# A change to a kernel

A Trainium2 kernel in raw Bass. Each change is traced through the code before it is run; then its result is given, and at the end why.

## The inputs

From the reference program:

~~~python
kernel_name = 'mk_decoder_preln_d2_seqx_r4_d5b6ad'
~~~

The reference program's inputs, by name, type and shape:

~~~text
x: float32 [4, 512, 256]
ctx_512: float32 [4, 1024, 128]
L0_attn_Wq: float32 [256, 256]
L0_attn_bq: float32 [256]
L0_attn_Wk: float32 [256, 256]
L0_attn_bk: float32 [256]
L0_attn_Wv: float32 [256, 256]
L0_attn_bv: float32 [256]
L0_xattn_Wk: float32 [256, 256]
L0_xattn_bk: float32 [256]
L0_xattn_Wq: float32 [256, 256]
L0_xattn_bq: float32 [256]
L0_xattn_Wv: float32 [256, 256]
L0_xattn_bv: float32 [256]
L0_xattn_Wck: float32 [128, 256]
L0_xattn_bck: float32 [256]
L0_xattn_Wcq: float32 [256, 256]
L0_xattn_bcq: float32 [256]
L0_xattn_Wcv: float32 [128, 256]
L0_xattn_bcv: float32 [256]
L0_xattn_Wp: float32 [256, 256]
L0_xattn_bp: float32 [256]
L0_ffn_weight: float32 [256, 256]
L0_ffn_bias: float32 [256]
L1_attn_W_qkv: float32 [256, 768]
L1_attn_b_qkv: float32 [768]
L1_attn_W_out: float32 [256, 256]
L1_attn_b_out: float32 [256]
L1_attn_w_sur: float32 [256]
L1_attn_b_sur: float32 []
L1_attn_threshold: float32 []
L1_xattn_ln1_g: float32 [256]
L1_xattn_ln1_b: float32 [256]
L1_xattn_ln2_g: float32 [256]
L1_xattn_ln2_b: float32 [256]
L1_xattn_a1_wq: float32 [16, 256, 32]
L1_xattn_a1_wk: float32 [16, 256, 32]
L1_xattn_a1_wv: float32 [16, 256, 32]
L1_xattn_a1_li1_w: float32 [512, 256]
L1_xattn_a1_li1_b: float32 [256]
L1_xattn_a1_lnx_g: float32 [256]
L1_xattn_a1_lnx_b: float32 [256]
L1_xattn_a1_lny_g: float32 [256]
L1_xattn_a1_lny_b: float32 [256]
L1_xattn_a1_ln3_g: float32 [256]
L1_xattn_a1_ln3_b: float32 [256]
L1_xattn_a1_li2_w: float32 [256, 1024]
L1_xattn_a1_li2_b: float32 [1024]
L1_xattn_a1_li3_w: float32 [1024, 256]
L1_xattn_a1_li3_b: float32 [256]
L1_xattn_a2_wq: float32 [16, 256, 32]
L1_xattn_a2_wk: float32 [16, 128, 32]
L1_xattn_a2_wv: float32 [16, 128, 32]
L1_xattn_a2_li1_w: float32 [512, 256]
L1_xattn_a2_li1_b: float32 [256]
L1_xattn_a2_lnx_g: float32 [256]
L1_xattn_a2_lnx_b: float32 [256]
L1_xattn_a2_lny_g: float32 [128]
L1_xattn_a2_lny_b: float32 [128]
L1_xattn_a2_ln3_g: float32 [256]
L1_xattn_a2_ln3_b: float32 [256]
L1_xattn_a2_li2_w: float32 [256, 1024]
L1_xattn_a2_li2_b: float32 [1024]
L1_xattn_a2_li3_w: float32 [1024, 256]
L1_xattn_a2_li3_b: float32 [256]
L1_ffn_Wg: float32 [256, 8]
L1_ffn_bg: float32 [8]
L1_ffn_W1: float32 [8, 256, 1024]
L1_ffn_b1: float32 [8, 1024]
L1_ffn_W2: float32 [8, 1024, 256]
L1_ffn_b2: float32 [8, 256]
~~~

## The kernel

This version passes the check below. Parts that the changes do not touch are left out, as marked.

~~~python
from contextlib import ExitStack, contextmanager
import concourse.bass as bass
from concourse import mybir
F32 = mybir.dt.float32
BF16 = mybir.dt.bfloat16
U32 = mybir.dt.uint32
ALU = mybir.AluOpType
ACT = mybir.ActivationFunctionType
AX = mybir.AxisListType
P = 128
B, T, C = 4, 512, 256
TC, CC = 1024, 128
QT, KT, CT = T // P, C // P, TC // P
H, J = 16, 4
HG, W = H // J, 32
D16 = C // H
BANK = 512
EPS = 1e-5
# ... lines 19 to 24 left out
def build(nc, dram, out):
    ctx = ExitStack()
    with ctx:
        ctx.enter_context(nc.allow_non_contiguous_dma(reason="bias vectors to columns, once"))
        psum = ctx.enter_context(nc.psum_tensor("psum", [P, 8, BANK], F32))
        x5 = nc.dram_tensor("x_after_layers", [B, P, QT, C], F32, kind="Internal").ap()
        ident = ctx.enter_context(nc.sbuf_tensor("ident", [P, P], F32))
        nhalf = ctx.enter_context(nc.sbuf_tensor("nhalf", [P, QT * QT], F32))
        b1c = ctx.enter_context(nc.sbuf_tensor("b1c", [P, NE, FT], F32))
# ... lines 34 to 40 left out
def stage(nc, tag, *names):
    with ExitStack() as s:
        sems = [s.enter_context(nc.semaphore(f"{tag}_{n}")) for n in names]
        with nc.Block() as block:
            yield (block, *sems)
        nums = sorted(x.num for x in sems)
        while nums:
            n = next((i for i, v in enumerate(nums) if v != nums[0] + i), len(nums))
            nc.all_engine_barrier(sems_to_clear=range(nums[0], nums[0] + n))
            nums = nums[n:]
def chained(eng, sem):
    count = [0]
    def then(ins):
        count[0] += 1
        ins.then_inc(sem, 1)
        eng.wait_ge(sem, count[0])
    return then
def norm_stats(nc, tag, src, stats, mv, rstd, eps_var, nhalf, n, sems):
    chain, var_ready, rstd_ready = sems
    def on_vector(dve, then, i=0, src=src, row=None):
# ... lines 61 to 78 left out
def decoder_layers(nc, es, dram, x5, psum, ident, nhalf, b1c):
    def sb(name, shape, dt=F32):
        return es.enter_context(nc.sbuf_tensor(name, shape, dt))
# ... lines 82 to 89 left out
    wBck = sb("wBck", [P, 1, 2 * C])
    wBv, wBcv = sb("wBv", [P, KT, C]), sb("wBcv", [P, 1, C])
    wBp = sb("wBp", [P, HG, C])
    colB, colQK = sb("colB", [P, 2, HG]), sb("colQK", [P, 4, HG])
# ... lines 94 to 102 left out
    R = {n: rows[:, i, :] for i, n in enumerate(
# ... lines 104 to 107 left out
    Ccol, at, column_of = {}, 0, {}
# ... lines 109 to 124 left out
    xh = x_pair[:, 0:2, :].rearrange("p a (b n) -> p (a b) n", n=C)
    xT = x_pair[:, 2:4, :]
    cT, cnT = c_pair[:, 0:1, :], c_pair[:, 1:2, :]
    yT = sb("yT", [P, HG, T])
    stack = sb("stack", [P, 16384], BF16)
# ... lines 130 to 136 left out
    stats, mv = sb("stats", [P, CT, 6]), sb("mv", [P, CT, 2])
    eps_var, rstd = sb("eps_var", [P, CT]), sb("rstd", [P, CT])
    small, inverse = sb("small", [P, 32]), sb("inverse", [P, QT * J])
    yT2 = yT[:, KT:2 * KT, :]
    work = stack[:, :].bitcast(F32)
    hT = work[:, 0:FT * T].rearrange("p (f n) -> p f n", f=FT)
    V = vbig[:, 0:QT * H * W].rearrange("p (k n) -> p k n", k=QT)
    Vc = vbig[:, :].rearrange("p (k n) -> p k n", k=CT)
# ... lines 145 to 150 stand in the diff
    def load_qkv(eng, i):
        if i == 0:
            for m, n in enumerate("qkv"):
                eng.dma_start(wA[:, :, m * C:(m + 1) * C],
                              dram[f"L0_attn_W{n}"].rearrange("(k p) n -> p k n", p=P)).then_inc(slot_loaded[i], 16)
            return
        for w, n in ((w1q, "wq"), (w1k, "wk"), (w1v, "wv")) if i == 1 else ((w2q, "wq"),):
# ... lines 158 to 164 left out
    context = prob[:, 0, :, :].rearrange("p a (t n) -> p (a t) n", n=CC)
    normed_context = prob[:, 1, :, :].rearrange("p a (t n) -> p (a t) n", n=CC)
    def load_context(eng, which):
        eng.dma_start(context[:, :, :], dram["ctx_512"][which].rearrange("o (t p) c -> p (o t) c", p=P)).then_inc(rows_in, 16)
# ... lines 169 to 180 left out
        then(dve.tensor_reduce(amax, s3, AX.X, ALU.max, apply_absolute_value=True))
# ... lines 182 to 198 left out
    amax, scale, rscale = (ob[:, i * 32:(i + 1) * 32] for i in range(3))
# ... lines 200 to 203 left out
    n_late = [0]
    with stage(nc, "start", "blanked", "cleared", "shaped", "zeroed", "linear_in", "small_in", "small_turned", "columns",
# ... lines 206 to 208 left out
        heads = [(w, dram[f"L0_xattn_{n}"].rearrange("(k p) n -> p k n", p=P), raw)
                 for w, n, raw in zip((wBq, wBk, wBcq, wBck), ("Wq", "Wk", "Wcq", "Wck"), unpadded)]
        n_small = len(column_of) + 7
        early_rows, late_rows = list(R.items())[:4], list(R.items())[4:]
        @block.sync
        def _(sp):
# ... lines 215 to 220 stand in the diff
            for w, source, raw in heads:
                sp.dma_start(raw[:, 0:w.shape[1], :], source).then_inc(raw_in, 16)
            late(wBv[:, :, :], dram["L0_xattn_Wv"].rearrange("(k p) n -> p k n", p=P))
            late(wBcv[:, :, :], dram["L0_xattn_Wcv"].rearrange("(k p) n -> p k n", p=P))
            sp.wait_ge(zeroed, 2)
            for dst, n in ((wBp, "L0_xattn_Wp"), (wDo, "L1_attn_W_out")):
# ... lines 227 to 239 left out
        def _(act):
# ... lines 241 to 243 left out
            for i, n in enumerate(("bv", "bcv", "bq", "bk", "bcq", "bck")):
                at_ = n_cols + i * HG
                places = yT[at_:at_ + HG, 0, 0:P].rearrange("g (j w) -> g j w", w=W)
                act.dma_start(places[:, :, 0:D16] if i < 2 else places[:, :, D16:W],
                              dram[f"L0_xattn_{n}"].rearrange("(g j d) -> g j d", j=J, d=D16)).then_inc(small_in, 16)
# ... lines 249 to 252 left out
            act.wait_ge(raw_in, 16 * len(heads))
# ... lines 254 to 258 left out
            for n, dst in late_rows:
                act.dma_start(dst, spread(dram[n])).then_inc(loads, 16)
# ... lines 261 to 264 left out
            act.copy(colQK[:, :, :].rearrange("p i g -> p (i g)"), psum[:, KT, n_cols + 2 * HG:n_rows]).then_inc(columns, 1)
# ... lines 266 to 324 left out
    def keep_running(pe, times, bank, at=3 * P):
        for _ in range(times):
            pe.matmul(psum[:, bank, at:at + P], ident[:, :], ident[:, :], start=True, stop=True, skip_group_check=True)
    def norm(tag, src, dst=None, turns=(), gain=None, n=QT, width=C, also=None, first=None, more=(), idle=(0, 0),
             beside=None):
        kts = width // P
        passes = [(src, dst, gain)] + list(more)
        jobs, before, loading = first or ((), None, None)
        names = ("dc", "var_ready", "rstd_ready", "normed", "turned", "raw_turned", "summed", "made",
                 "prepared", "pc", "beside_summed")
        with stage(nc, tag, *names) as (block, dc, var_ready, rstd_ready, normed, turned, raw_turned,
# ... lines 336 to 340 left out
                def _(sp):
                    loading(sp)
            @block.gpsimd
            def _(pool):
                if before is not None:
                    before(pool, chained(pool, pc))
                    pool.sem_inc(prepared, 1)
                for i in range(len(passes)):
                    on_pool(pool, i)
            @block.vector
            def _(dve):
# ... lines 352 to 361 left out
                for i, (src_, dst_, gain_) in enumerate(passes):
# ... lines 363 to 367 left out
                    for t in range(n):
                        ins = dve.tensor_scalar(dst_[:, t, :], src_[:, t, :], mv[:, t, 0:1], rstd[:, t:t + 1],
# ... lines 370 to 428 left out
    def products(tag, jobs, before=None, start_wait=None, storing=None):
        on = {"act": [j for j in jobs if j[0] == "act"], "dve": [j for j in jobs if j[0] == "dve"]}
# ... lines 431 to 454 left out
            def _(act):
                evacuate(act, "act")
            @block.vector
            def _(dve):
                if before is not None:
                    dve.wait_ge(prepared, 1)
                evacuate(dve, "dve")
            @block.gpsimd
            def _(pool):
                if before is not None:
                    before(pool, chained(pool, pc))
                    pool.sem_inc(prepared, 1)
            if storing is not None:
                @block.sync
                def _(sp):
                    for t in range(QT):
                        sp.wait_ge(dve_free, t + 1)
                        storing(sp, t).then_inc(stored, 16)
                    sp.wait_ge(stored, 16 * QT)
# ... lines 474 to 507 left out
        kts, halves, scale = n_keys // P, n_keys // BANK, W ** -0.5
# ... lines 509 to 553 left out
        before = list(range(n_before))
# ... lines 555 to 822 left out
    def narrow_heads(tag, q, k, v, V, n_keys, QTg, KTg, MQ, MK, causal=False, add=None, ready=0):
        (wq, bq, srcQ), (wk, bk, srcK), wv = q, k, v
        kts, halves, scale = n_keys // P, n_keys // BANK, D16 ** -0.5
# ... lines 826 to 872 left out
        before = list(range(n_before))
# ... lines 874 to 898 left out
        with stage(nc, tag, "projected", "taken", "split_by_pool", "stored", "placed_a", "placed_b", "measured", "freed",
# ... lines 900 to 1045 left out
            def _(act):
# ... lines 1047 to 1052 left out
                for i, (kind, g, h) in enumerate(jobs):
# ... lines 1054 to 1064 left out
                    bias = (bq if kind == "q" else bk)[:, g:g + 1]
# ... lines 1066 to 1074 left out
                for n, (g, kt) in enumerate(steps):
                    q0 = first_query(kt)
                    for p in range(2):
# ... lines 1078 to 1081 left out
                        act.activation(prob[:, i % 4, :, q0:T], psum[:, 2 * p:2 * p + 2, q0:T], ACT.Exp,
                                       scale=scale).then_inc(exped, 1)
# ... lines 1084 to 1102 left out
            def _(dve):
# ... lines 1104 to 1130 left out
                dve.memset(V[:, :, :].rearrange("p t (h w) -> p (t h) w", w=W)[:, :, D16:W], 1.0).then_inc(pads_one, 1)
# ... lines 1132 to 1152 left out
    def invert(dve, g, gathered, inverted):
        dve.wait_ge(gathered, g + 1)
        dve.reciprocal(inverse[:, :], psum[:, 6 + g % 2, 0:QT * J]).then_inc(inverted, 1)
# ... lines 1156 to 1164 left out
    def divide(dve, then, g, spread_in, divided, g0=0, add=None):
        bank = psum[:, 6 + g % 2, :]
        dve.wait_ge(spread_in, g + 1)
        if add is None:
            dve.tensor_tensor(yT[:, g0 + g, :], ob[:, :], bank, ALU.mult).then_inc(divided, 1)
        else:
            then(dve.tensor_tensor(ob[:, :], ob[:, :], bank, ALU.mult))
            dve.scalar_tensor_tensor(yT[:, g0 + g, :], ob[:, :], add[:, g0 + g:g0 + g + 1],
                                     yT[:, g0 + g, :], ALU.add, ALU.add).then_inc(divided, 1)
        dve.wait_ge(divided, g + 1)
    e = Shared()
    e.Ccol, e.R, e.ROWS, e.V, e.Vc, e.add_rows, e.amax = \
        Ccol, R, ROWS, V, Vc, add_rows, amax
    e.whole_heads, e.stack, e.colQK, e.nhalf, e.minus_one = whole_heads, stack, colQK, nhalf, minus_one
    e.keep_running = keep_running
    e.narrow_heads, e.avg, e.bA, e.bD, e.cT, e.cnT, e.colB = \
        narrow_heads, avg, bA, bD, cT, cnT, colB
    e.dram, e.hT, e.ident, e.into_rows, e.load_qkv = \
        dram, hT, ident, into_rows, load_qkv
# ... lines 1184 to 1189 stand in the diff
        load_kv, kv_loaded, a2_stored, a2_terms, a2_keys, a2_values
    e.parts2, e.prob, e.products, e.psum,  e.quantise, e.stats, e.hide_below = \
        parts2, prob, products, psum, quantise, stats, hide_below
    e.q_stack, e.rs, e.rscale, e.scal, e.scale, e.slot_loaded, e.sm, e.small = \
        q_stack, rs, rscale, scal, scale, slot_loaded, sm, small
    e.vbig, e.w1k, e.w1q, e.w1v, e.w2k = \
        vbig, w1k, w1q, w1v, w2k
    e.w2q, e.w2v, e.wA, e.wBck, e.wBcq, e.wBcv, e.wBk = \
# ... lines 1198 to 1200 left out
    e.w_li2, e.w_li3, e.w_sur, e.work, e.x, e.x5, e.xT = \
        w_li2, w_li3, w_sur, work, x, x5, xT
    e.xa, e.xh, e.xo, e.yT, e.yT2 = \
# ... lines 1204 to 1206 left out
    e.loads, e.n_late = loads, n_late[0]
    e.x_pair, e.c_all, e.vbig_all, e.prob_all, e.parts_all = x_pair, c_all, vbig_all, prob_all, parts_all
    with nc.Fori(0, B, hint_back_edge=True) as b:
        batch(e, b)
    with stage(nc, "after", "unused") as (block, _u):
        @block.sync
# ... lines 1213 to 1226 stand in the diff
                 [(xT, Ccol[a1 + "lnx_g"], Ccol[a1 + "lnx_b"]), (yT2, Ccol[a1 + "lny_g"], Ccol[a1 + "lny_b"])])
    work, stack = e.work, e.stack
    e.whole_heads("e1", (e.w1q, xT), (e.w1k, yT2), e.w1v, e.V, T,
                  work[:, 0:2048].rearrange("p (g n) -> p g n", g=HG), work[:, 2048:4096].rearrange("p (g n) -> p g n", g=HG),
                  stack[:, 8192:12288].rearrange("p (s j n) -> p s j n", s=2, j=J),
                  stack[:, 12288:16384].rearrange("p (s j n) -> p s j n", s=2, j=J),
# ... lines 1233 to 1243 left out
    mlp_unit(e, 2, xa, storing=lambda sp, t: sp.dma_start(x5[:, t, :], xa[:, t, :]), following=following)
# ... lines 1245 to 1249 left out
def twice_normed(e, first, gain, turns):
    nc, psum, ident, x, xh, xa = e.nc, e.psum, e.ident, e.x, e.xh, e.xa
    stats, mv, eps_var, rstd = e.stats, e.mv, e.eps_var, e.rstd
    jobs, row, _none = first
    N = 2 * P
    HALVES = ((0, 1), (2, 3))
    with stage(nc, "Do", "prepared", "joined", "added", "dc", "var_ready", "rstd_ready", "normed", "turned") as (
            block, prepared, joined, added, dc, var_ready, rstd_ready, normed, turned):
        @block.tensor
        def _(pe):
# ... lines 1260 to 1263 left out
            for h in range(2):
                e.keep_running(pe, (24, 14)[h], 3)
                pe.wait_ge(normed, 2 * h + 2)
# ... lines 1267 to 1273 left out
        def _(act):
            for h in range(2):
                act.wait_ge(turned, h + 1)
                for target, g, b_ in turns:
                    for k in range(KT):
                        act.activation(target[:, k, h * N:(h + 1) * N], psum[:, h, k * N:(k + 1) * N], ACT.Identity,
                                       bias=b_[:, k:k + 1], scale=g[:, k:k + 1])
        @block.gpsimd
        def _(pool):
            for t in range(QT):
                pool.tensor_tensor(x[:, t, :], x[:, t, :], row, ALU.add).then_inc(prepared, 1)
            for h in range(2):
                s = slice(2 * h, 2 * h + 2)
                for i in range(2):
                    pool.wait_ge(var_ready, 2 * h + i + 1)
                    pool.tensor_tensor(rstd[:, s], eps_var[:, s], e.nhalf[:, 0:2], ALU.pow).then_inc(rstd_ready, 1)
        @block.vector
        def _(dve):
            then = chained(dve, dc)
            def join(t):
                dve.wait_ge(joined, t + 1)
                dve.wait_ge(prepared, t + 1)
                jobs[t][1](dve, psum[:, 4 + t, 0:C]).then_inc(added, 1)
                dve.wait_ge(added, t + 1)
                return dve.bn_stats(stats[:, t, :], x[:, t, :])
            def variance(h, factor, shift):
                for t in HALVES[h]:
                    last = dve.bn_aggr(mv[:, t, :], stats[:, t, :])
                then(last)
                s = slice(2 * h, 2 * h + 2)
                dve.tensor_scalar(eps_var[:, s], mv[:, s, 1], factor, shift, ALU.mult, ALU.add).then_inc(var_ready, 1)
            def both_norms(h):
# ... lines 1306 to 1309 left out
                dve.wait_ge(rstd_ready, 2 * h + 1)
# ... lines 1311 to 1318 left out
            def normalise(h):
                dve.wait_ge(rstd_ready, 2 * h + 2)
                for t in HALVES[h]:
                    dve.tensor_scalar(xh[:, t, :], xa[:, t, :], mv[:, t, 0:1], rstd[:, t:t + 1],
                                      ALU.subtract, ALU.mult).then_inc(normed, 1)
# ... lines 1324 to 1333 left out
def mlp_unit(e, i, target, storing=None, then_norms=None, following=None):
    nc, psum, ident, R, Ccol = e.nc, e.psum, e.ident, e.R, e.Ccol
    a = f"L1_xattn_a{i}_"
    w_li1, xo, xa, xh, xT, hT, yT = e.w_li1[i - 1], e.xo, e.xa, e.xh, e.xT, e.hT, e.yT
    stats, mv, eps_var, rstd = e.stats, e.mv, e.eps_var, e.rstd
    ln3_g, ln3_b, li2_b = Ccol[a + "ln3_g"], Ccol[a + "ln3_b"], Ccol[a + "li2_b"]
    N = 2 * P
    HALVES = ((0, 1), (2, 3))
# ... lines 1342 to 1344 left out
    FALL = (2, 3, 4, 5)
# ... lines 1346 to 1352 left out
    with stage(nc, f"u{i}", "prepared", "joined", "added", "dc", "var_ready", "rstd_ready", "normed", "turned", "xT_in",
# ... lines 1354 to 1357 left out
        def _(sp):
            if i == 2:
                load_mlp(e, sp, 2)
            else:
                sp.dma_start(e.work[:, 4096:8192], e.a2_keys).then_inc(keys_in, 16)
                sp.dma_start(e.vbig[:, :], e.a2_values).then_inc(stored, 16)
                for g in range(1, HG):
                    sp.wait_ge(split, g)
                    sp.dma_start(e.a2_terms[g - 1].rearrange("i p n -> p i n"), terms[:, g - 1, :, :]).then_inc(stored, 16)
                sp.wait_ge(stored, 16 * HG)
            if storing is not None:
                e.load_context(sp, following)
                sp.wait_ge(spare, 2)
# ... lines 1371 to 1378 stand in the diff
                for k in range(HG):
                    if k == HG - 1:
                        pe.wait_ge(yT_in, t + 1)
                    last = pe.matmul(psum[:, t, 0:C], yT[:, k, t * P:(t + 1) * P], w_li1[:, k, :],
                                     start=(k == 0), stop=(k == HG - 1))
                last.then_inc(joined, 1)
            def turn(h, round_, bank):
                pe.wait_ge(normed, QT * round_ + 2 * h + 2)
# ... lines 1387 to 1391 left out
            def rise(h, f):
                m = h * FT + f
                if m in (2, 3):
                    pe.wait_ge(added, m - 1)
# ... lines 1396 to 1418 left out
            pe.wait_ge(added, QT)
# ... lines 1420 to 1432 left out
        def _(act):
            act.preload_act_table_set("gelu_and_others")
            def take(h, round_, bank):
                act.wait_ge(turned, 2 * round_ + h + 1)
                g, b_ = outs[round_]
                for k in range(KT):
                    act.activation(xT[:, k, queries(h)], psum[:, bank, k * N:(k + 1) * N], ACT.Identity,
                                   bias=b_[:, k:k + 1], scale=g[:, k:k + 1]).then_inc(xT_in, 1)
# ... lines 1441 to 1444 left out
            for m in range(2 * FT):
# ... lines 1446 to 1451 left out
                act.activation(hT[:, f, queries(h)], psum[:, RISE[m % 4], 0:N], ACT.Gelu,
                               bias=li2_b[:, f:f + 1]).then_inc(acted, 1)
# ... lines 1454 to 1457 left out
        def _(pool):
# ... lines 1459 to 1467 left out
            for h in range(2):
                pool.wait_ge(normed, 2 * h + 2)
                for n, part in enumerate(parts):
                    for t in HALVES[h]:
                        p_ = part[:, t, :] if len(part.shape) == 3 else part
                        ins = pool.tensor_tensor(xo[:, t, :], xo[:, t, :], p_, ALU.add)
                    then(ins)
                pool.sem_inc(spare, 1)
            if i == 1:
                for g in range(1, HG):
                    pool.wait_ge(rounded, g)
                    pool.tensor_tensor(terms[:, g - 1, 1, :], keys[:, g, :], terms[:, g - 1, 0, :],
                                       ALU.subtract).then_inc(split, 1)
# ... lines 1481 to 1485 left out
        def _(dve):
            then = chained(dve, dc)
            def join(t):
                dve.wait_ge(joined, t + 1)
                dve.wait_ge(prepared, t + 1)
                dve.tensor_tensor(xo[:, t, :], psum[:, t, 0:C], xo[:, t, :], ALU.add).then_inc(added, 1)
                dve.wait_ge(added, t + 1)
                return dve.bn_stats(stats[:, t, :], xo[:, t, :])
            def variance(h):
                for t in HALVES[h]:
                    last = dve.bn_aggr(mv[:, t, :], stats[:, t, :])
                then(last)
                s = slice(2 * h, 2 * h + 2)
                dve.tensor_scalar(eps_var[:, s], mv[:, s, 1], EPS, None, ALU.add).then_inc(var_ready, 1)
            def normalise(n, h, src):
                dve.wait_ge(rstd_ready, n)
                for t in HALVES[h]:
                    dve.tensor_scalar(xh[:, t, :], src[:, t, :], mv[:, t, 0:1], rstd[:, t:t + 1],
                                      ALU.subtract, ALU.mult).then_inc(normed, 1)
            for t in range(QT):
                part = slice(t * P, (t + 1) * P)
                dve.reciprocal(e.rs[:, part], psum[:, 7, part]).then_inc(inverted, 1)
# ... lines 1508 to 1517 left out
            for h in range(2):
                dve.wait_ge(spare, h + 1)
                for t in HALVES[h]:
                    dve.wait_ge(fallen, t + 1)
                    ins = dve.tensor_tensor(target[:, t, :], psum[:, FALL[t], 0:C], xo[:, t, :], ALU.add)
                    ins.then_inc(done, 1)
# ... lines 1524 to 1530 left out
                dve.wait_ge(rstd_ready, 3 + 2 * h)
# ... lines 1532 to 1534 left out
                for t in HALVES[h]:
                    last = dve.scalar_tensor_tensor(xa[:, t, :], xa[:, t, :], rstd[:, t:t + 1], bias_row, ALU.mult, ALU.add)
                then(last)
                for t in HALVES[h]:
                    last = dve.bn_stats(stats[:, t, :], xa[:, t, :])
                then(last)
# ... lines 1541 to 1550 stand in the diff
    mv = e.scr[:, 32:32 + 2 * QT].rearrange("p (t s) -> p t s", s=2)
# ... lines 1552 to 1560 stand in the diff
            for t in range(CT):
                last = pe.transpose(psum[:, 6 + t // 4, t % 4 * P:(t % 4 + 1) * P], context[:, t, :], ident[:, :])
            last.then_inc(raw_turned, 1)
            e.keep_running(pe, 2, 5)
            for h in range(2):
                pe.wait_ge(normed, 2 * h + 2)
# ... lines 1567 to 1571 left out
            pe.wait_ge(e.slot_loaded[0], 48)
            for i, (t, n0, n) in enumerate(parts):
                if i >= 4:
                    pe.wait_ge(taken, i - 3)
                pe.wait_ge(xT_in, t // 2 + 1)
                for k in range(KT):
# ... lines 1578 to 1598 stand in the diff
                s = slice(2 * h, 2 * h + 2)
                pool.wait_ge(var_ready, h + 1)
                pool.tensor_tensor(rstd[:, s], eps_var[:, s], e.nhalf[:, 0:2], ALU.pow).then_inc(rstd_ready, 1)
            pool.wait_ge(var_ready, 3)
            pool.tensor_tensor(e.rstd[:, 0:CT], e.eps_var[:, 0:CT], e.nhalf[:, 0:CT], ALU.pow).then_inc(rstd_ready, 1)
        @block.vector
        def _(dve):
            then = chained(dve, dc)
            def variance(h):
                for t in HALVES[h]:
                    last = dve.bn_stats(stats[:, t, :], x[:, t, :])
                then(last)
                for t in HALVES[h]:
                    last = dve.bn_aggr(mv[:, t, :], stats[:, t, :])
                then(last)
                s = slice(2 * h, 2 * h + 2)
                dve.tensor_scalar(eps_var[:, s], mv[:, s, 1], EPS, None, ALU.add).then_inc(var_ready, 1)
            def normalise(h):
                dve.wait_ge(rstd_ready, h + 1)
                for t in HALVES[h]:
                    dve.tensor_scalar(xh[:, t, :], x[:, t, :], mv[:, t, 0:1], rstd[:, t:t + 1],
                                      ALU.subtract, ALU.mult).then_inc(normed, 1)
            def take(i):
                t, n0, n = parts[i]
                dve.wait_ge(summed, i + 1)
                dve.tensor_tensor(qkv[:, t, n0:n0 + n], psum[:, 2 + i % 4, 0:n], e.bA[:, n0:n0 + n], ALU.add).then_inc(taken, 1)
            def normalise_context(t):
# ... lines 1626 to 1632 stand in the diff
            normalise(0)
            normalise(1)
            for t in range(CT):
                last = dve.bn_stats(e.stats[:, t, :], context[:, t, :])
            then(last)
            for t in range(CT):
                last = dve.bn_aggr(e.mv[:, t, :], e.stats[:, t, :])
            then(last)
            dve.tensor_scalar(e.eps_var[:, 0:CT], e.mv[:, 0:CT, 1], EPS, None, ALU.add).then_inc(var_ready, 1)
            for i in range(len(parts)):
                take(i)
                if i >= 1 and i < 5:
# ... lines 1645 to 1653 stand in the diff
    qAT, kAT = qkT[:, 0:KT, :], qkT[:, KT:2 * KT, :]
    klT = e.work[:, 2048:2048 + KT * L].rearrange("p (k n) -> p k n", k=KT)
    k2T = e.work[:, 2304:2304 + QT * L].rearrange("p (t n) -> p t n", t=QT)
# ... lines 1657 to 1675 stand in the diff
        def _(sp):
            sp.wait_ge(e.loads, 16 * e.n_late)
            e.load_kv(sp)
# ... lines 1679 to 1794 stand in the diff
                   stack[:, 12288:16384].rearrange("p (s j n) -> p s j n", s=2, j=J), causal=True)
# ... lines 1796 to 1802 stand in the diff
    e.norm("Bo", x, xh, first=first)
    sc = [e.vbig[:, i * QT * C:(i + 1) * QT * C].rearrange("p (t n) -> p t n", t=QT) for i in range(3)]
    keys = e.work[:, 4096:8192].rearrange("p (g n) -> p g n", g=HG)
    values = e.work[:, 0:4096].rearrange("p (t n) -> p t n", t=CT)
    jobs = [("k", g, h) for g in range(HG) for h in range(2)] + [("v", t, 0) for t in range(CT)]
    with stage(nc, "Cq", "dc", "quant", "turned", "projected", "taken") as (
            block, dc, quant, turned, projected, taken):
        @block.sync
        def _(sp):
            sp.wait_ge(taken, 2 * HG)
            sp.dma_start(e.a2_keys, e.work[:, 4096:8192]).then_inc(e.a2_stored, 16)
            sp.wait_ge(taken, len(jobs))
            sp.dma_start(e.a2_values, e.work[:, 0:4096]).then_inc(e.a2_stored, 16)
        @block.vector
        def _(dve):
            then = chained(dve, dc)
            e.quantise(dve, then, xh[:, :, :], QT, *sc, e.amax, e.scale, e.rscale)
            dve.sem_inc(quant, 1)
# ... lines 1821 to 1839 left out
        def _(act):
            for i, (kind, g, h) in enumerate(jobs):
                act.wait_ge(projected, i + 1)
                bank = psum[:, 2 + i % 4, :]
                if kind == "v":
                    act.copy(values[:, g, :], bank).then_inc(taken, 1)
                    continue
                act.copy(keys[:, g, h * BANK:(h + 1) * BANK], bank).then_inc(taken, 1)
# ... lines 1848 to 1850 left out
def hyperbolic_attention(e, first):
    nc, psum, x, V, ident, xo, xT = e.nc, e.psum, e.x, e.V, e.ident, e.xo, e.xT
# ... lines 1853 to 1968 left out
        def _(sp):
            e.load_qkv(sp, 1)
# ... lines 1971 to 2188 left out
NTL, TL = B * T * 2 // 256 + NE - 1, 256
def mixture(nc, es, dram, x5, out, psum, ident, nhalf, b1c):
    def sb(name, shape, dt=F32):
        return es.enter_context(nc.sbuf_tensor(name, shape, dt))
    NT = B * QT
# ... lines 2194 to 2219 left out
    stats, mv = sb("mstats", [P, NT, 6]), sb("mmv", [P, NT, 2])
    eps_var, rstd = sb("mev", [P, NT]), sb("mrstd", [P, NT])
# ... lines 2222 to 2236 left out
        def _(sp):
            for b in range(B):
                sp.dma_start(xs[:, b * QT:(b + 1) * QT, :], x5[b]).then_inc(batch_in[b], 16)
            sp.dma_start(wg[:, :, :], dram["L1_ffn_Wg"].rearrange("(k p) n -> p k n", p=P)).then_inc(in_, 16)
            sp.dma_start(bg[:, :], dram["L1_ffn_bg"].partition_broadcast(P)).then_inc(in_, 16)
            sp.dma_start(b2s[:, :], dram["L1_ffn_b2"]).then_inc(in_, 16)
            sp.wait_ge(in_, 16 * 3)
# ... lines 2244 to 2276 left out
            def normalise(b):
                dve.wait_ge(rstd_ready, b + 1)
                for t in range(b * QT, (b + 1) * QT):
                    dve.tensor_scalar(xn[0][:, t, 0:C], xs[:, t, :], mv[:, t, 0:1], rstd[:, t:t + 1],
                                      ALU.subtract, ALU.mult).then_inc(normed, 1)
# ... lines 2282 to 2398 left out
        def _(act):
            act.wait_ge(ready, 1)
            act.activation(ex[:, :, :], lg[:, :, :], ACT.Exp).then_inc(exped, 1)
            for i in range(4):
                act.wait_ge(turned, i + 1)
                act.copy(combT[:, i * T:(i + 1) * T], psum[0:NE, i, :]).then_inc(exped, 1)
# ... lines 2405 to 2423 left out
        def _(pool):
            pool.wait_ge(placed, 1)
            pool.wait_ge(cleared, n_cleared)
            for t in range(NT):
                for i in range(2):
                    pool.indirect_dma_start(out=x_sorted[:, :], out_offset=bass.IndirectOffsetOnAxis(
                        ap=pos[:, i, t:t + 1], axis=0), in_=xn[i][:, t, :], in_offset=None).then_inc(sent, 16)
# ... lines 2431 to 2470 left out
        def _(pool):
            for t in range(NTL):
                for a in range(halves):
                    pool.wait_ge(yready, halves * t + a + 1)
                    pool.indirect_dma_start(out=y_rows[:, :], out_offset=bass.IndirectOffsetOnAxis(
                        ap=xg[:, t % XS, a, C + 1:C + 2].bitcast(U32), axis=0), in_=yg[:, t % 2, a, :],
                        in_offset=None).then_inc(y_out[t % 2], 16)
# ... lines 2478 to 2574 left out
~~~

## The check

Each version is built for the chip and then run in the instruction-level simulator with its race detector on. The run must end, and the outputs must be finite and agree with the reference within bounds. A version can fail by a data race, a semaphore race, a deadlock, NaN or inf, wrong values, a read of memory that it has not written, or a refusal by the build. The simulator fills memory that was never written with NaN and refuses most reads of bytes that still belong to an earlier tile.

## Change 1, to the kernel above

~~~diff
--- before.py
+++ after.py
@@ -145,6 +145,7 @@
     pm = xh[:, :, :].rearrange("p a (b n) -> p a b n", b=2)
     loads = es.enter_context(nc.semaphore("params_loaded"))
     rows_in = es.enter_context(nc.semaphore("rows_in"))
+    rows_out = es.enter_context(nc.semaphore("rows_out"))
     slot_loaded = [es.enter_context(nc.semaphore(f"slot_loaded{i}")) for i in range(3)]
     kv_loaded, a2_stored = (es.enter_context(nc.semaphore(n)) for n in ("kv_loaded", "a2_stored"))
     mlp_loaded = es.enter_context(nc.semaphore("mlp_loaded"))
@@ -215,6 +216,7 @@
             def late(dst, src):
                 sp.dma_start(dst, src).then_inc(loads, 16)
                 n_late[0] += 1
+            sp.sem_inc(rows_out, 16 * QT)
             sp.dma_start(xa[:, 0:KT, :], dram["L0_ffn_weight"].rearrange("(k p) n -> p k n", p=P)).then_inc(linear_in, 16)
             load_x(sp, slice(0, 1))
             load_qkv(sp, 0)
@@ -1184,6 +1186,7 @@
     e.mlp_loaded, e.nc, e.norm, e.ob, e.gather_sums, e.invert, e.spread_inverses, e.divide, e.identb = \
         mlp_loaded, nc, norm, ob, gather_sums, invert, spread_inverses, divide, identb
     e.mv, e.eps_var, e.rstd = mv, eps_var, rstd
+    e.rows_out = rows_out
     e.rows_in, e.load_x, e.load_context, e.context, e.normed_context, e.scr = \
         rows_in, load_x, load_context, context, normed_context, scr
     e.load_kv, e.kv_loaded, e.a2_stored, e.a2_terms, e.a2_keys, e.a2_values = \
@@ -1213,14 +1216,15 @@
         def _(sp):
             sp.wait_ge(slot_loaded[0], 48)
             sp.wait_ge(rows_in, 32)
+            sp.wait_ge(rows_out, 16 * QT)
 def batch(e, b):
     nc, dram, psum, R, Ccol, ident = e.nc, e.dram, e.psum, e.R, e.Ccol, e.ident
     x, xh, xa, xo, xT, yT2, yT = e.x, e.xh, e.xa, e.xo, e.xT, e.yT2, e.yT
     one = bass.ds(b, 1)
     following = bass.ds((b + 1) & (B - 1), 1)
     a2 = "L1_xattn_a2_"
-    beginning(e, (Ccol[a2 + "lny_g"], Ccol[a2 + "lny_b"]))
-    landmark_attention(e)
+    beginning(e)
+    landmark_attention(e, (Ccol[a2 + "lny_g"], Ccol[a2 + "lny_b"]))
     last_products = hyperbolic_attention(e, fp6_linear(e, standard_attention(e)))
     a1 = "L1_xattn_a1_"
     twice_normed(e, last_products, (R["L1_xattn_ln1_g"], R["L1_xattn_ln1_b"]),
@@ -1371,8 +1375,7 @@
                 e.load_x(sp, following)
                 for t in range(QT):
                     sp.wait_ge(done, t + 1)
-                    storing(sp, t).then_inc(stored, 16)
-                sp.wait_ge(stored, 16 * QT)
+                    storing(sp, t).then_inc(e.rows_out, 16)
         @block.tensor
         def _(pe):
             def join(t):
@@ -1541,10 +1544,10 @@
                 variance(h)
                 normalise(4 + 2 * h, h, xa)
     clear(nc, e.mlp_loaded)
-def beginning(e, affine):
+def beginning(e):
     nc, psum, ident, x, xh, xT = e.nc, e.psum, e.ident, e.x, e.xh, e.xT
     qkv = e.vbig[:, 0:QT * 3 * C].rearrange("p (t n) -> p t n", t=QT)
-    context, cn, cT, cnT = e.context, e.normed_context, e.cT, e.cnT
+    context, cn, cT = e.context, e.normed_context, e.cT
     N = 2 * P
     HALVES = ((0, 1), (2, 3))
     stats = e.scr[:, 0:6 * QT].rearrange("p (t s) -> p t s", s=6)
@@ -1552,9 +1555,12 @@
     eps_var, rstd = e.scr[:, 48:48 + QT], e.scr[:, 64:64 + QT]
     parts = [(t, n0, n) for t in range(QT) for n0, n in ((0, 2 * C), (2 * C, C))]
     with stage(nc, "front", "dc", "var_ready", "rstd_ready", "normed", "turned", "xT_in", "summed", "taken",
-               "raw_turned", "raw_in", "cn_made", "cn_turned") as (
+               "raw_turned") as (
             block, dc, var_ready, rstd_ready, normed, turned, xT_in, summed, taken,
-            raw_turned, raw_in, cn_made, cn_turned):
+            raw_turned):
+        @block.sync
+        def _(sp):
+            sp.wait_ge(e.rows_out, 16 * QT)
         @block.tensor
         def _(pe):
             pe.wait_ge(e.rows_in, 32)
@@ -1578,21 +1584,14 @@
                     last = pe.matmul(psum[:, 2 + i % 4, 0:n], xT[:, k, t * P:(t + 1) * P], e.wA[:, k, n0:n0 + n],
                                      start=(k == 0), stop=(k == KT - 1))
                 last.then_inc(summed, 1)
-            pe.wait_ge(raw_in, 1)
-            pe.wait_ge(cn_made, CT)
-            for t in range(CT):
-                last = pe.transpose(psum[:, 6 + t // 4, t % 4 * P:(t % 4 + 1) * P], cn[:, t, :], ident[:, :])
-            last.then_inc(cn_turned, 1)
+            e.keep_running(pe, 4, 1)
         @block.scalar
         def _(act):
             act.wait_ge(raw_turned, 1)
-            act.copy(cT.rearrange("p k (a n) -> p (k a) n", n=BANK), psum[:, 6:8, :]).then_inc(raw_in, 1)
+            act.copy(cT.rearrange("p k (a n) -> p (k a) n", n=BANK), psum[:, 6:8, :])
             for h in range(2):
                 act.wait_ge(turned, h + 1)
                 act.copy(xT[:, :, h * N:(h + 1) * N], psum[:, h, :].rearrange("p (k n) -> p k n", k=KT)).then_inc(xT_in, 1)
-            act.wait_ge(cn_turned, 1)
-            act.activation(cnT.rearrange("p k (a n) -> p (k a) n", n=BANK), psum[:, 6:8, :], ACT.Identity,
-                           bias=affine[1][:, 0:1], scale=affine[0][:, 0:1])
         @block.gpsimd
         def _(pool):
             for h in range(2):
@@ -1626,7 +1625,7 @@
                 if t == 0:
                     dve.wait_ge(rstd_ready, 3)
                 dve.tensor_scalar(cn[:, t, :], context[:, t, :], e.mv[:, t, 0:1], e.rstd[:, t:t + 1],
-                                  ALU.subtract, ALU.mult).then_inc(cn_made, 1)
+                                  ALU.subtract, ALU.mult)
             dve.wait_ge(e.rows_in, 32)
             variance(0)
             variance(1)
@@ -1645,9 +1644,10 @@
                     normalise_context(2 * i - 2)
                     normalise_context(2 * i - 1)
     nc.all_engine_barrier(sems_to_clear=range(e.rows_in.num, e.slot_loaded[0].num + 1))
-def landmark_attention(e):
-    nc, psum, x, ident = e.nc, e.psum, e.x, e.ident
+def landmark_attention(e, affine):
+    nc, psum, x, xh, xT, ident = e.nc, e.psum, e.x, e.xh, e.xT, e.ident
     L = 64
+    N = 2 * P
     qkv = e.vbig[:, 0:QT * 3 * C].rearrange("p (t n) -> p t n", t=QT)
     k3 = e.yT[:, 0:2, :].rearrange("p a (t n) -> p (a t) n", n=C)
     qkT = e.work[:, 0:4 * T].rearrange("p (a n) -> p a n", a=4)
@@ -1657,19 +1657,23 @@
     mid = e.work[0:L, 2560:2560 + C]
     k1T = e.work[0:L, 3072:3072 + T]
     mxq, sums = e.small[:, 0:8], e.small[:, 8:16]
+    stats, mv, eps_var, rstd = e.stats, e.mv, e.eps_var, e.rstd
     context_keys = e.context_keys
     parts_of_keys = [(g, h) for g in range(HG) for h in range(TC // BANK)]
-    BY_DVE = range(2, 6)
+    KEY_BANK = (0, 1, 2, 3, 4, 5, 6, 1)
     HALVES = ((0, 1), (2, 3))
+    late_values = [CT - 4 + i for i in range(4)]
     def key_part(i):
         g, h = parts_of_keys[i]
         return context_keys[:, g, h * BANK:(h + 1) * BANK]
     def key_bias(i):
         g = parts_of_keys[i][0]
         return e.colQK[:, 3, g:g + 1]
-    with stage(nc, "Asm", "keyed", "keys_by_act", "keys_by_dve", "maxed", "exped", "dc", "soft", "turned", "copied", "lm", "lm_in", "k2",
-               "k2_in", "k1_in", "md", "md_in", "fin") as (
-            block, keyed, keys_by_act, keys_by_dve, maxed, exped, dc, soft, turned, copied, lm, lm_in, k2, k2_in, k1_in, md, md_in, fin):
+    with stage(nc, "Asm", "keyed", "keys_by_act", "keys_by_dve", "maxed", "exped", "dc", "soft", "turned", "copied", "lm", "lm_in",
+               "k2", "k2_in", "k1", "k1_in", "md", "md_in", "fin", "added", "var_ready", "rstd_ready", "normed", "x_turned",
+               "cn_turned", "valued") as (
+            block, keyed, keys_by_act, keys_by_dve, maxed, exped, dc, soft, turned, copied, lm, lm_in,
+            k2, k2_in, k1, k1_in, md, md_in, fin, added, var_ready, rstd_ready, normed, x_turned, cn_turned, valued):
         def half(t, i):
             return qkv[:, t, i * C:(i + 1) * C]
         @block.sync
@@ -1679,116 +1683,178 @@
         @block.vector
         def _(dve):
             then = chained(dve, dc)
-            for t in range(QT):
-                ins = dve.tensor_reduce(mxq[:, 2 * t:2 * t + 2],
-                                        qkv[:, t, 0:2 * C].rearrange("p (i n) -> p i n", i=2), AX.X, ALU.max,
-                                        negate=True)
-            ins.then_inc(maxed, 1)
-            for i in BY_DVE:
+            def take_key(i):
                 dve.wait_ge(keyed, i + 1)
-                dve.tensor_scalar(key_part(i), psum[:, i, :], key_bias(i), None, ALU.add).then_inc(keys_by_dve, 1)
-            dve.wait_ge(exped, 8)
-            then(dve.reciprocal(sums, sums))
-            for t in range(QT):
-                for i in range(2):
-                    ins = dve.tensor_scalar(half(t, i), half(t, i), sums[:, 2 * t + i:2 * t + i + 1], None, ALU.mult)
-                ins.then_inc(soft, 1)
+                dve.tensor_scalar(key_part(i), psum[:, KEY_BANK[i], :], key_bias(i), None, ALU.add).then_inc(keys_by_dve, 1)
+            def divide(h):
+                dve.wait_ge(exped, 4 * h + 4)
+                s = slice(4 * h, 4 * h + 4)
+                then(dve.reciprocal(sums[:, s], sums[:, s]))
+                for t in HALVES[h]:
+                    for i in range(2):
+                        ins = dve.tensor_scalar(half(t, i), half(t, i), sums[:, 2 * t + i:2 * t + i + 1], None, ALU.mult)
+                    ins.then_inc(soft, 1)
+            def join(t):
+                dve.wait_ge(fin, t + 1)
+                dve.tensor_tensor(x[:, t, :], psum[:, t, 0:C], x[:, t, :], ALU.add).then_inc(added, 1)
+            def variance(h):
+                for t in HALVES[h]:
+                    dve.wait_ge(added, t + 1)
+                    last = dve.bn_stats(stats[:, t, :], x[:, t, :])
+                then(last)
+                for t in HALVES[h]:
+                    last = dve.bn_aggr(mv[:, t, :], stats[:, t, :])
+                then(last)
+                s = slice(2 * h, 2 * h + 2)
+                dve.tensor_scalar(eps_var[:, s], mv[:, s, 1], EPS, None, ALU.add).then_inc(var_ready, 1)
+            def normalise(h):
+                dve.wait_ge(rstd_ready, h + 1)
+                for t in HALVES[h]:
+                    dve.tensor_scalar(xh[:, t, :], x[:, t, :], mv[:, t, 0:1], rstd[:, t:t + 1],
+                                      ALU.subtract, ALU.mult).then_inc(normed, 1)
+            for h in range(2):
+                for t in HALVES[h]:
+                    ins = dve.tensor_reduce(mxq[:, 2 * t:2 * t + 2],
+                                            qkv[:, t, 0:2 * C].rearrange("p (i n) -> p i n", i=2), AX.X, ALU.max,
+                                            negate=True)
+                ins.then_inc(maxed, 1)
+            take_key(0)
+            divide(0)
+            take_key(1)
+            divide(1)
+            take_key(4)
+            take_key(5)
+            dve.wait_ge(lm, 1)
+            dve.tensor_copy(klT, psum[:, 7, 0:KT * L].rearrange("p (k n) -> p k n", k=KT)).then_inc(lm_in, 1)
             dve.wait_ge(soft, QT)
             for t in range(QT):
                 ins = dve.tensor_tensor(k3[:, t, :], half(t, 1), half(t, 2), ALU.mult)
             then(ins)
-            dve.wait_ge(lm, 1)
-            dve.tensor_copy(klT, psum[:, 4, 0:KT * L].rearrange("p (k n) -> p k n", k=KT)).then_inc(lm_in, 1)
             dve.wait_ge(k2, 1)
             dve.tensor_copy(k2T, psum[:, 5, 0:QT * L].rearrange("p (t n) -> p t n", t=QT)).then_inc(k2_in, 1)
             dve.wait_ge(md, 1)
             dve.tensor_copy(mid, psum[0:L, 7, 0:C]).then_inc(md_in, 1)
-            for t in range(QT):
-                dve.wait_ge(fin, t + 1)
-                dve.tensor_tensor(x[:, t, :], psum[:, t, 0:C], x[:, t, :], ALU.add)
+            join(0)
+            join(1)
+            variance(0)
+            join(2)
+            join(3)
+            variance(1)
+            normalise(0)
+            normalise(1)
+        @block.gpsimd
+        def _(pool):
+            for h in range(2):
+                s = slice(2 * h, 2 * h + 2)
+                pool.wait_ge(var_ready, h + 1)
+                pool.tensor_tensor(rstd[:, s], eps_var[:, s], e.nhalf[:, 0:2], ALU.pow).then_inc(rstd_ready, 1)
         @block.scalar
         def _(act):
             def take_key(i):
                 act.wait_ge(keyed, i + 1)
-                act.activation(key_part(i), psum[:, i, :], ACT.Identity, bias=key_bias(i)).then_inc(keys_by_act, 1)
-            take_key(0)
-            take_key(1)
-            act.wait_ge(maxed, 1)
-            for t in range(QT):
+                act.activation(key_part(i), psum[:, KEY_BANK[i], :], ACT.Identity, bias=key_bias(i)).then_inc(keys_by_act, 1)
+            def copy_turned(h):
+                act.wait_ge(turned, h + 1)
+                act.copy(qkT[:, :, h * N:(h + 1) * N],
+                         psum[:, 2 * h:2 * h + 2, :].rearrange("p b (c n) -> p (b c) n", n=N)).then_inc(copied, 1)
+            for h in range(2):
+                act.wait_ge(maxed, h + 1)
+                for t in HALVES[h]:
+                    for i in range(2):
+                        c = 2 * t + i
+                        act.activation(half(t, i), half(t, i), ACT.Exp, bias=mxq[:, c:c + 1],
+                                       accum_out=sums[:, c:c + 1]).then_inc(exped, 1)
+            take_key(2)
+            take_key(3)
+            copy_turned(0)
+            copy_turned(1)
+            take_key(6)
+            act.wait_ge(k1, 1)
+            act.copy(k1T, psum[0:L, 0, 0:T]).then_inc(k1_in, 1)
+            take_key(7)
+            act.wait_ge(cn_turned, 1)
+            act.activation(e.cnT.rearrange("p k (a n) -> p (k a) n", n=BANK), psum[:, 6:8, :], ACT.Identity,
+                           bias=affine[1][:, 0:1], scale=affine[0][:, 0:1])
+            for a in range(2):
+                act.wait_ge(valued, a + 1)
                 for i in range(2):
-                    c = 2 * t + i
-                    act.activation(half(t, i), half(t, i), ACT.Exp, bias=mxq[:, c:c + 1],
-                                   accum_out=sums[:, c:c + 1]).then_inc(exped, 1)
-            take_key(6)
-            take_key(7)
+                    act.copy(e.Vc[:, late_values[2 * a + i], :].rearrange("p (h w) -> p h w", w=W)[:, :, 0:D16],
+                             psum[:, 4 + a, i * C:(i + 1) * C].rearrange("p (h w) -> p h w", w=D16))
             for h in range(2):
-                act.wait_ge(turned, h + 1)
-                act.copy(qkT[:, :, h * 2 * P:(h + 1) * 2 * P],
-                         psum[:, 2 * h:2 * h + 2, :].rearrange("p b (c n) -> p (b c) n", n=2 * P)).then_inc(copied, 1)
-            act.wait_ge(k2, 1)
-            act.copy(k1T, psum[0:L, 6, 0:T]).then_inc(k1_in, 1)
+                act.wait_ge(x_turned, h + 1)
+                act.copy(xT[:, :, h * N:(h + 1) * N], psum[:, h, :].rearrange("p (k n) -> p k n", k=KT))
         @block.tensor
         def _(pe):
-            for i, (g, h) in enumerate(parts_of_keys):
-                pe.matmul(psum[:, i, :], e.wBck[:, 0, g * P:(g + 1) * P], e.cT[:, 0, h * BANK:(h + 1) * BANK],
+            def key(i):
+                g, h = parts_of_keys[i]
+                pe.matmul(psum[:, KEY_BANK[i], :], e.wBck[:, 0, g * P:(g + 1) * P], e.cT[:, 0, h * BANK:(h + 1) * BANK],
                           start=True, stop=True).then_inc(keyed, 1)
-            pe.wait_ge(keys_by_act, 2)
-            e.keep_running(pe, 4, 0)
+            for i in range(6):
+                key(i)
+            pe.wait_ge(keys_by_dve, 2)
             for h in range(2):
                 if h:
-                    pe.wait_ge(keys_by_dve, 2)
+                    pe.wait_ge(keys_by_act, 2)
                 for t in HALVES[h]:
                     pe.wait_ge(soft, t + 1)
                     for i in range(2):
                         for k in range(KT):
-                            c = k * 2 * P + t % 2 * P
+                            c = k * N + t % 2 * P
                             last = pe.transpose(psum[:, 2 * h + i, c:c + P],
                                                 qkv[:, t, i * C + k * P:i * C + (k + 1) * P], ident[:, :])
                 last.then_inc(turned, 1)
-                if h == 0:
-                    pe.wait_ge(keys_by_dve, 3)
                 for t in HALVES[h]:
                     for k in range(KT):
-                        last = pe.matmul(psum[:, 4, k * L + 16 * t:k * L + 16 * t + 16],
+                        last = pe.matmul(psum[:, 7, k * L + 16 * t:k * L + 16 * t + 16],
                                          qkv[:, t, C + k * P:C + (k + 1) * P], e.avg[:, :],
                                          start=(t == 0 and k == 0), stop=True, skip_group_check=True)
             last.then_inc(lm, 1)
+            key(6)
             pe.wait_ge(keys_by_dve, 4)
-            pe.wait_ge(keys_by_act, 4)
             pe.wait_ge(lm_in, 1)
             pe.wait_ge(copied, 2)
-            for k in range(KT):
-                pe.matmul(psum[0:L, 6, :], klT[:, k, :], qAT[:, k, :], start=(k == 0), stop=(k == KT - 1))
             for t in range(QT):
                 for k in range(KT):
                     last = pe.matmul(psum[:, 5, t * L:(t + 1) * L], kAT[:, k, t * P:(t + 1) * P], klT[:, k, :],
                                      start=(t == 0 and k == 0), stop=(k == KT - 1), skip_group_check=True)
             last.then_inc(k2, 1)
+            for k in range(KT):
+                last = pe.matmul(psum[0:L, 0, :], klT[:, k, :], qAT[:, k, :], start=(k == 0), stop=(k == KT - 1))
+            last.then_inc(k1, 1)
             pe.wait_ge(k2_in, 1)
             for t in range(QT):
                 last = pe.matmul(psum[0:L, 7, 0:C], k2T[:, t, :], k3[:, t, :], start=(t == 0), stop=(t == QT - 1))
             last.then_inc(md, 1)
+            key(7)
             pe.wait_ge(md_in, 1)
             pe.wait_ge(k1_in, 1)
             for t in range(QT):
+                if t == 1:
+                    pe.wait_ge(keys_by_act, 4)
                 pe.matmul(psum[:, t, 0:C], k1T[:, t * P:(t + 1) * P], mid, start=True, stop=True).then_inc(fin, 1)
+            pe.wait_ge(keys_by_act, 3)
+            for t in range(CT):
+                last = pe.transpose(psum[:, 6 + t // 4, t % 4 * P:(t % 4 + 1) * P], e.normed_context[:, t, :], ident[:, :])
+            last.then_inc(cn_turned, 1)
+            for a in range(2):
+                for i in range(2):
+                    t = late_values[2 * a + i]
+                    last = pe.matmul(psum[:, 4 + a, i * C:(i + 1) * C], e.cT[:, 0, t * P:(t + 1) * P], e.wBcv[:, 0, :],
+                                     start=True, stop=True)
+                last.then_inc(valued, 1)
+            pe.wait_ge(added, QT)
+            e.keep_running(pe, 3, 3)
+            for h in range(2):
+                pe.wait_ge(normed, 2 * h + 2)
+                for k in range(KT):
+                    for t in HALVES[h]:
+                        c = k * N + t % 2 * P
+                        last = pe.transpose(psum[:, h, c:c + P], xh[:, t, k * P:(k + 1) * P], ident[:, :])
+                last.then_inc(x_turned, 1)
+            e.keep_running(pe, 4, 3)
 def standard_attention(e):
     x, xT, V, Vc = e.x, e.xT, e.V, e.Vc
-    work, stack, colQK, psum = e.work, e.stack, e.colQK, e.psum
-    ready = 2
-    def late_values(pe, summed):
-        for a in range(ready):
-            for i in range(2):
-                last = pe.matmul(psum[:, 4 + a, i * C:(i + 1) * C], e.cT[:, 0, (CT - 2 * ready + 2 * a + i) * P:(CT - 2 * ready + 2 * a + i + 1) * P],
-                                 e.wBcv[:, 0, :], start=True, stop=True)
-            last.then_inc(summed, 1)
-    def take_late_values(act, summed):
-        for a in range(ready):
-            act.wait_ge(summed, a + 1)
-            for i in range(2):
-                act.copy(Vc[:, CT - 2 * ready + 2 * a + i, :].rearrange("p (h w) -> p h w", w=W)[:, :, 0:D16],
-                         psum[:, 4 + a, i * C:(i + 1) * C].rearrange("p (h w) -> p h w", w=D16))
-    e.norm("n2", x, e.xh, turns=[(xT, None, None)], idle=(8, 5), beside=(late_values, take_late_values))
+    work, stack, colQK = e.work, e.stack, e.colQK
     e.narrow_heads("Ba", (e.wBq, colQK[:, 0, :], xT), (e.wBk, colQK[:, 1, :], xT), e.wBv, V, T,
                    work[:, 0:2048].rearrange("p (g n) -> p g n", g=HG), work[:, 2048:4096].rearrange("p (g n) -> p g n", g=HG),
                    stack[:, 8192:12288].rearrange("p (s j n) -> p s j n", s=2, j=J),
@@ -1796,7 +1862,7 @@
     e.narrow_heads("Bca", (e.wBcq, colQK[:, 2, :], xT), (e.wBck, colQK[:, 3, :], e.cT), e.wBcv, Vc, TC,
                    work[:, 0:2048].rearrange("p (g n) -> p g n", g=HG), e.context_keys,
                    stack[:, 12288:16384].rearrange("p (s j n) -> p s j n", s=2, j=J),
-                   stack[:, 4096:12288].rearrange("p (s j n) -> p s j n", s=2, j=J), add=e.colB[:, 0, :], ready=ready)
+                   stack[:, 4096:12288].rearrange("p (s j n) -> p s j n", s=2, j=J), add=e.colB[:, 0, :], ready=2)
     return e.into_rows(x, x, e.yT, e.wBp), e.add_rows(x, e.R["L0_xattn_bp"]), lambda sp: load_mlp(e, sp, 1)
 def fp6_linear(e, first):
     nc, psum, x, xh = e.nc, e.psum, e.x, e.xh
~~~

### Trace

1. Hunks in order.
 - `decoder_layers`: new semaphore `rows_out`, allocated between `rows_in` and `slot_loaded`.
 - start/sync: `sp.sem_inc(rows_out, 16 * QT)`, i.e. 64.
 - Shared object: `e.rows_out`.
 - stage `after`, `batch`: SP also waits `rows_out` at 64; `affine` moves from `beginning` to `landmark_attention`.
 - `mlp_unit`: stores of `xa` to `x5` count on `rows_out`; the wait on `stored` goes.
 - `beginning`: `raw_in`, `cn_made`, `cn_turned` and the transposes of `cn` go; SP waits `rows_out`; `keep_running` on bank 1.
 - `landmark_attention` ("Asm"): new `KEY_BANK`, per-half softmax, late `Vc` tiles, `cnT`, and the norm of `x` into `xh` and `xT`; banks 0 to 7, seven more semaphores.
 - `standard_attention`: norm "n2" with its `beside` work goes; `ready=2` becomes a literal.

2. Does `rows_out` balance? Start gives 64. The front SP of batch 0 waits for 64, and the stage ends. Then `sems_to_clear=range(e.rows_in.num, e.slot_loaded[0].num + 1)` runs, which takes in `rows_out` if numbers follow allocation. Unit 2 issues four stores of 16 each, giving 64. Batches 1 to 3 repeat this, and the last 64 meets the wait in "after". Only the full total is awaited, as the Trainium skill's DMA page requires. Each clear follows the SP wait through the barrier, and no store is in flight then. The question closes.

3. Can a store still be reading `xa` when it is rewritten? The remaining work of unit 2 after `done` does not rewrite `xa` for i == 2 in the printed lines. The next batch's front writes `xh`, `cn`, `cT`, `qkv`, `xT` and scratch, and its SP wait precedes the end of the stage. `load_x` targets `x`, a different name. The reader of `x5` in `mixture` comes after "after". This closes.

4. Front without the second turn. `cn` is written by DVE and now read by PE in Asm, after the barrier. Can `cn` be overwritten in Asm before `cn_turned`? It lies in `prob[:, 1]`. `context_keys` is written in Asm, but it must live through "Ba" to be read in "Bca", and "Ba" writes `prob[:, i % 4, ...]`, so the two cannot share bytes. `keep_running(pe, 4, 1)` writes bank 1 after PE has waited `xT_in` for t = 3, value 2, so ACT has read bank 1. This closes.

5. Asm banks. Keys 0 to 5 fill banks 0 to 5.
 - `pe.wait_ge(keys_by_dve, 2)` covers keys 0 and 1, so transposes for h = 0 may use banks 0, 1.
 - For h = 1, `keys_by_act` 2 covers keys 2, 3 in banks 2, 3. Landmarks go to bank 7, untouched so far.
 - Key 6 goes to bank 6. `keys_by_dve` 4 frees bank 5 for `k2`; `copied` 2 frees banks 0 to 3; `k1` takes bank 0.
 - `md` in bank 7 follows `lm_in`. Key 7 takes bank 1 after `copied`.
 - `fin` t = 0 waits `k1_in`; t = 1 waits `keys_by_act` 4; banks 2, 3 are free.
 - `cn` transposes use banks 6, 7 after key 6 and `md_in`. Late values use banks 4, 5 after `keys_by_dve` 4 and `k2_in`.
 - `x_turned` uses banks 0, 1 and the fillers bank 3, after `added` 4.
No bank is met by two engines at once.

6. Is there a cycle? DVE: key 0, divide(0) on `exped` 4, key 1, divide(1) on `exped` 8, keys 4 and 5, then `lm`. ACT: eight exponentials on `maxed` 1 and 2, keys 2, 3, `copy_turned`, key 6, `k1`, key 7. PE issues the first six keys unconditionally, then waits only on these. Key 6 is issued before the wait on `lm_in`; key 7 before `fin` 1. DVE `added` feeds PE, and `var_ready`, `rstd_ready`, `normed` run DVE, Pool, DVE, PE. No cycle.

7. Late `Vc` against `qkv`. `Vc` tile 4 starts at float 2048 of `vbig`; `qkv` tile 2 spans 1536 to 2304 and tile 3 2304 to 3072, so tiles 4 and 5 overwrite live `qkv` bytes. The last readers are PE's transposes and landmarks and DVE's `k3`. DVE's `then(ins)` completes `k3` before `md_in`; PE waits `md_in` before the matmuls that raise `valued`, and ACT waits `valued`. Ordered by `pe.wait_ge(md_in, 1)`.

8. The norm in Asm. `added` is awaited before `bn_stats`, `then` orders the statistics, and `rstd_ready` and `normed` reach 2 and 4. ACT copies `xT` plainly, matching the old `(xT, None, None)`. `cnT` gets gain and bias as before. Operands are legal; Pool touches SBUF only.

9. New operand of PE in Asm: `e.wBcv[:, 0, :]`. Who writes it? Start: `late(wBcv[:, :, :], dram["L0_xattn_Wcv"]...)`, which is `sp.dma_start(dst, src).then_inc(loads, 16)`. Where is `loads` awaited? In Asm's own sync block: `sp.wait_ge(e.loads, 16 * e.n_late)`, before `e.load_kv(sp)`. That is SP only, in the same stage.
Before the change, `wBcv` was read in "n2", a stage later, so Asm's closing barrier carried SP's wait to PE. Now PE reads it inside Asm. PE's waits there are `keys_by_dve`, `keys_by_act`, `soft`, `lm_in`, `copied`, `k2_in`, `md_in`, `k1_in`, then `added` and `normed`. Those are raised by DVE or ACT, and neither waits for `loads` or for SP in Asm. The bodies of all Asm engines are printed.

10. Could an earlier stage have awaited `loads`? The printed part of start waits `zeroed` and `raw_in`, and front's printed waits are `rows_in`, `slot_loaded[0]`, `rows_out`; some lines of both are left out. The wait for the complete `n_late` count in Asm shows where late loads are meant to be collected. The DMA page states that only the completion semaphore orders a DMA's bytes, so issue long before is no closing argument. On batch 0 nothing printed orders the DMA write of `wBcv` with PE's four value matmuls.

11. Weighing. Semaphore counts, banks, the `qkv` overlap and deadlock all close. The `wBcv` read stands open: a DMA write and a TensorE read of the same SBUF bytes with no path between them in the first batch. The bytes would probably have landed in time, so values would look right, but the race detector is on. The forecast is a data race, with the left-out lines of start as the remaining doubt.

Verdict before the run: it fails with a data race (chance of passing: 27 in 100).

### Result

The version failed with a data race.

~~~text
RaceCondition: Single-core race (core 0)
READ(wBcv) without proper synchronization with prior op WRITE(wBcv) that updates params_loaded to 32, but this READ only waited on params_loaded >= 0. The prior op is SDMA packets on HWDGE queue of SP (qSPDynamicHW) engines 0,1,2,3,4,5,6,7,8,9,10,11,12,13,14,15 (#10 on engine 0).
Prior Instruction I-63 :  SP DMACopy out=[dt.float32@wBcv_set:[[256, 128], [1, 256]]] in=[dt.float32@in_L0_xattn_Wcv_set:[[256, 128], [1, 256]]] queue=qSPDynamicHW mode=Copy oob_is_err=True cce_op=AluOpType.bypass single_packet=False ant_dge_precooked=True  update:S[params_loaded]+=16
Current Instruction I-651 :  PE Matmult out=[dt.float32@psum_set+2048:[[4096, 128], [1, 256]]] in=[dt.float32@wBcv_set:[[256, 128], [1, 256]], dt.float32@c_pair_set+512:[[2056, 128], [1, 128]]] start_tensor_calc=True stop_tensor_calc=True tile_size=(128, 128) tile_position=(0, 0) 
~~~

## Trying a fix

Steps 9 and 10 found this: I-63, the SP load of `wBcv` that raises `params_loaded` to 32, and I-651, a value matmul on PE that waited for 0. PE needs its own wait for `16 * e.n_late`, directly before those matmuls.

~~~diff
--- before.py
+++ after.py
@@ -1837,4 +1837,5 @@
                 last = pe.transpose(psum[:, 6 + t // 4, t % 4 * P:(t % 4 + 1) * P], e.normed_context[:, t, :], ident[:, :])
             last.then_inc(cn_turned, 1)
+            pe.wait_ge(e.loads, 16 * e.n_late)
             for a in range(2):
                 for i in range(2):
~~~

PE now waits for the same total that SP awaits in this stage, so all of the `wBcv` load lies before the four value matmuls. The loads were issued in the start stage and wait on nothing in Asm, so no cycle arises. `loads` is allocated before `rows_in` and likely lies outside the cleared range, so later batches pass at once. A second race hidden in left-out lines, such as those of `load_kv`, remains the main risk. Chance of passing: 85 in 100.

The patched version passed the check.

The run confirms that PE lacked this wait and that no second fault hid behind it in the simulator; the patched version was not run on a chip. The patch cures the fault and takes back nothing of the change. On the first batch the value matmuls, and what PE issues after them, wait until `loads` reaches `16 * e.n_late`, not for `wBcv` alone. That `n_late` also counts the rows that ACT loads on `loads` rests on left-out lines.

## Why change 1 failed

The deciding rule is from the Trainium skill's DMA page: a transfer has landed only once its full completion count has arrived. Because the late loads share `loads`, only the total shows that a given one is in. Before the change, Asm's closing barrier followed SP's wait, so "n2" began after the load had landed. On a chip nothing would order the matmul after the load either, so it could use stale weights in the first batch.

The trace in hindsight. The forecast was right, with the right cause. Step 9 decided it.

Step 1 is false in "seven more semaphores": Asm goes from 17 names to 25, eight more (`k1`, `added`, `var_ready`, `rstd_ready`, `normed`, `x_turned`, `cn_turned`, `valued`).

Step 3 on `xa`, step 4 on where `context_keys` lies, and step 10 on earlier waits rested on left-out lines. The message settles step 10: no earlier wait on `params_loaded` reached PE. Step 10's list of front's printed waits is also incomplete, since it leaves out those on the stage's own semaphores, such as `normed` and `taken`; the result does not turn on it. The patched version, which adds only the PE wait, leaves the `rows_out`, bank and `vbig` arrangements as they were, and the simulator accepted them together.

To carry over. When work moves earlier, check for each operand loaded by DMA that a wait for that load still comes before the read, made by the reader itself or carried to it by a semaphore or a barrier. A wait on another engine that only a stage's closing barrier carries does not cover reads inside that stage.
